# A change to a kernel

A Trainium2 kernel in Tile for eight cores. Each change is traced through the code before it is run; then its result is given, and at the end why.

## The inputs

From the reference program:

~~~python
kernel_name = 'mk_seq_postln_d1_jaxref_r8_e4ae38'
~~~

The reference program's inputs, by name, type and shape, before any split over the cores:

~~~text
L0_attn_hidden_states: bfloat16 [1, 1024, 512]
L0_attn_w_in: bfloat16 [1284, 512]
L0_attn_conv_w: bfloat16 [768, 4]
L0_attn_conv_b: bfloat16 [768]
L0_attn_A_log: bfloat16 [4]
L0_attn_D: bfloat16 [4]
L0_attn_dt_bias: bfloat16 [4]
L0_attn_w_out: bfloat16 [512, 512]
L0_attn_ln1_w: bfloat16 [512]
L0_attn_ln2_w: bfloat16 [512]
L0_attn_gate_w: bfloat16 [1792, 512]
L0_attn_up_w: bfloat16 [1792, 512]
L0_attn_down_w: bfloat16 [512, 1792]
L0_ffn_W_gate: bfloat16 [1376, 512]
L0_ffn_W_up: bfloat16 [1376, 512]
L0_ffn_W_down: bfloat16 [512, 1376]
~~~

## The kernel

This version passes the check below.

~~~python
import numpy as np
from concourse import bass, mybir
AF = mybir.ActivationFunctionType
OP = mybir.AluOpType
BF = mybir.dt.bfloat16
F32 = mybir.dt.float32
ET = mybir.EngineType
EPS = 1e-5
MESH = ("core_a", "core_b", "hbm")
F1, F2 = 1792, 1376
N1, N2 = F1 // 4, F2 // 4
def input_shard_spec():
    rows = (MESH, None)
    quad = (("core_b", "hbm"), "core_a")
    return {
        "L0_attn_gate_w": quad,
        "L0_attn_up_w": quad,
        "L0_attn_down_w": rows,
        "L0_attn_w_out": quad,
        "L0_ffn_W_gate": quad,
        "L0_ffn_W_up": quad,
        "L0_ffn_W_down": rows,
    }
def rank_table():
    tab = np.zeros((8, 128, 64), np.float32)
    for r in range(8):
        t = tab[r, :, :56].reshape(128, 7, 8)
        for j in range(7):
            for k in range(8):
                t[:, j, k] = 1.0 if j < k < r else 0.0
            tab[r, :, 56 + j] = 0.0 if j < r else -30000.0
        tab[r, :, 63] = 1.0 if r else 0.0
    return tab
A1, A2 = 256, 192
B1, B2 = N1 - A1, N2 - A2
def blocks(na, nb):
    out = [(0, i, 128) for i in range(0, 4 * na, 128)]
    return out + [(1, i, min(128, 4 * nb - i)) for i in range(0, 4 * nb, 128)]
BLK1, BLK2 = blocks(A1, B1), blocks(A2, B2)
NA1, NA2 = 4 * A1 // 128, 4 * A2 // 128
GRP1 = [[0, 1, 2, 3], [4, 5, 6, 7], [8, 9, 10, 11], [12, 13]]
GRP2 = [[0, 1, 2], [3, 4, 5], [6, 7, 8], [9, 10]]
def kernel(tc, ins, outs):
    nc = tc.nc
    V, A, G, T = nc.vector, nc.scalar, nc.gpsimd, nc.tensor
    x = ins["L0_attn_hidden_states"][0]
    w_in = ins["L0_attn_w_in"]
    tab_d = nc.inline_tensor(rank_table(), name="rank_tab")
    with tc.sbuf_pool(name="sb", bufs=1) as P, tc.psum_pool(name="ps", bufs=1) as PS, \
            tc.manual_schedule(engines={ET.PE, ET.Activation, ET.DVE, ET.Pool}):
        t = lambda shape, dt, name: P.tile(shape, dt, name=name)
        bank = [PS.tile([128, 512], F32, name=f"bank{i}") for i in range(8)]
        flat = lambda ap: ap.rearrange("p a b -> p (a b)")
        xt = t([128, 512], BF, "xt")
        xh = t([4, 512], BF, "xh")
        wdt = t([4, 512], BF, "wdt")
        wx = t([128, 4, 256], BF, "wx")
        wc = t([128, 4, 512], BF, "wc")
        wz = t([128, 4, 512], BF, "wz")
        cw = t([128, 6, 4], BF, "cw")
        gs_ = t([112, 4, 256], BF, "gs_")
        us_ = t([112, 4, 256], BF, "us_")
        os_ = t([128, 256], BF, "os_")
        ds_ = t([64, F1], BF, "ds_")
        Gs_ = t([86, 4, 256], BF, "Gs_")
        Us_ = t([86, 4, 256], BF, "Us_")
        Ds_ = t([64, F2], BF, "Ds_")
        Dp_ = t([64, F2], BF, "Dp_")
        ln1 = t([128, 4], BF, "ln1")
        ln2 = t([128, 4], BF, "ln2")
        cb = t([128, 768], BF, "cb")
        hv = t([128, 3, 4], BF, "hv")
        tabt = t([128, 64], F32, "tabt")
        row = lambda n: ins[n].rearrange("(o h) -> o h", o=1)
        col = lambda n: ins[n].rearrange("(k p) -> p k", p=128)
        A.preload_act_table_set("natural_log_exp_and_others")
        V.memset(cb[:], 0.0)
        apid = nc.scalar.partition_id()
        A.dma_start(out=xt[:], in_=x[bass.ds(apid * 128, 128), :])
        A.dma_start(out=xh[:], in_=x[bass.ds(((apid + 7) % 8) * 128 + 124, 4), :])
        A.dma_start(out=tabt[:], in_=tab_d[bass.ds(apid, 1)].rearrange("o p f -> (o p) f"))
        A.dma_start(out=cb[0:1], in_=row("L0_attn_conv_b"))
        q = nc.sync
        q.dma_start(out=cw[:], in_=ins["L0_attn_conv_w"].rearrange("(b p) j -> p b j", p=128))
        q.dma_start(out=wdt[:], in_=w_in[1280:1284, :])
        q.dma_start(out=hv[:, 0], in_=row("L0_attn_dt_bias").to_broadcast([128, 4]))
        q.dma_start(out=hv[:, 1], in_=row("L0_attn_A_log").to_broadcast([128, 4]))
        q.dma_start_transpose(out=wx[:], in_=w_in[512:768, :])
        q.dma_start_transpose(out=wc[:], in_=w_in[768:1280, :])
        q.dma_start_transpose(out=wz[:], in_=w_in[0:512, :])
        q.dma_start(out=gs_[:], in_=ins["L0_attn_gate_w"].rearrange("(j p) d -> p j d", p=112))
        q.dma_start(out=us_[:], in_=ins["L0_attn_up_w"].rearrange("(j p) d -> p j d", p=112))
        q.dma_start(out=os_[:], in_=ins["L0_attn_w_out"][:, :])
        q.dma_start(out=ds_[:], in_=ins["L0_attn_down_w"][:, :])
        q.dma_start(out=Gs_[:], in_=ins["L0_ffn_W_gate"].rearrange("(j p) d -> p j d", p=86))
        onesb = t([128, 128], BF, "onesb")
        onesf = t([128, 128], F32, "onesf")
        halfb = t([128, 128], BF, "halfb")
        Ub = t([128, 128], BF, "Ub")
        Lb = t([128, 128], BF, "Lb")
        idb = t([128, 128], BF, "idb")
        idf = t([128, 128], F32, "idf")
        idh = t([128, 128], BF, "idh")
        eps = t([128, 1], F32, "eps")
        nhalf = t([128, 1], F32, "nhalf")
        warm = t([128, 512], BF, "warm")
        V.memset(warm[:], 0.0)
        V.memset(onesf[:], 1.0)
        tri = dict(fill=0.0, base=0)
        G.dma_start(out=ln1[:], in_=col("L0_attn_ln1_w"))
        G.memset(onesb[:], 1.0)
        G.memset(eps[:], EPS)
        G.affine_select(out=idb[:], in_=onesb[:], compare_op=OP.is_equal, pattern=[[-1, 128]], channel_multiplier=1, **tri)
        G.memset(halfb[:], 0.5)
        G.memset(nhalf[:], -0.5)
        G.affine_select(out=idh[:], in_=halfb[:], compare_op=OP.is_equal, pattern=[[-1, 128]], channel_multiplier=1, **tri)
        G.affine_select(out=Ub[:], in_=onesb[:], compare_op=OP.is_ge, pattern=[[1, 128]], channel_multiplier=-1, **tri)
        G.affine_select(out=idf[:], in_=onesf[:], compare_op=OP.is_equal, pattern=[[-1, 128]], channel_multiplier=1, **tri)
        G.affine_select(out=Lb[:], in_=onesb[:], compare_op=OP.is_gt, pattern=[[-1, 128]], channel_multiplier=1, **tri)
        mask = tabt[:, 63:64]
        halfr = halfb[:]
        def heat(n, b=1):
            for _ in range(n):
                T.matmul(bank[b][:], lhsT=warm[:, 0:128], rhs=warm[:], start=True, stop=True, skip_group_check=True)
        def rows_T(src, n, b):
            q = n // 4
            pt = bank[b][:].bitcast(BF)[:, 0:2 * n].rearrange("p (k f) -> p k f", k=2)
            for j in range(4):
                for k in range(2):
                    T.transpose(pt[:, k, j * q:(j + 1) * q], src[:, j, k * 128:(k + 1) * 128], idb[0:q, 0:q])
            return pt
        v4 = lambda ap: ap.rearrange("p (k f) -> p k f", k=4)
        bch = lambda ap: ap.unsqueeze(2).to_broadcast([128, 4, 128])
        rep = lambda ap: ap.unsqueeze(1).to_broadcast([128, 4, 128])
        s0 = t([128, 8], BF, "s0")
        sw = t([128, 256], BF, "sw")
        sA = t([128, 4, A1], BF, "sA")
        sB = t([128, 4, B1], BF, "sB")
        sdA = t([128, NA1, 64], BF, "sdA")
        sdB = t([128, 14 - NA1, 64], BF, "sdB")
        sFA = t([128, 4, A2], BF, "sFA")
        sFB = t([128, 4, B2], BF, "sFB")
        sDA = t([128, NA2, 64], BF, "sDA")
        sDB = t([128, 11 - NA2, 64], BF, "sDB")
        S = t([128, 512], BF, "S")
        g0 = t([128, 8, 8], BF, "g0")
        gw = t([128, 8, 256], BF, "gw")
        gA = t([128, 4, 8, A1], BF, "gA")
        gB = t([128, 4, 8, B1], BF, "gB")
        gdA = t([128, 8, NA1, 64], BF, "gdA")
        gdB = t([128, 8, 14 - NA1, 64], BF, "gdB")
        gFA = t([128, 4, 8, A2], BF, "gFA")
        gFB = t([128, 4, 8, B2], BF, "gFB")
        gDA = t([128, 8, NA2, 64], BF, "gDA")
        gDB = t([128, 8, 11 - NA2, 64], BF, "gDB")
        SA = t([128, 8, 512], BF, "SA")
        fin = t([128, 512], BF, "fin")
        finA = SA
        junk = t([128, 512], BF, "junk")
        junk2 = t([4, 512], BF, "junk2")
        ss1 = t([128, 2], F32, "ss1")
        r1 = t([128, 2], F32, "r1")
        ln1f = t([128, 4], F32, "ln1f")
        ln2f = t([128, 4], F32, "ln2f")
        cwf = t([128, 6, 4], F32, "cwf")
        diag = t([128, 6, 4, 128], BF, "diag")
        def dg(eng, b, js=range(4)):
            for j in js:
                if eng is V:
                    V.tensor_scalar(out=diag[:, b, j], in0=idh[:], scalar1=cwf[:, b, j:j + 1], scalar2=None, op0=OP.mult)
                elif eng is A:
                    A.mul(out=diag[:, b, j], in_=idh[:], mul=cwf[:, b, j:j + 1])
                else:
                    G.tensor_tensor(out=diag[:, b, j], in0=idh[:], in1=cw[:, b, j:j + 1].to_broadcast([128, 128]), op=OP.mult)
        V.memset(ss1[:], 512.0)
        heat(8)
        V.tensor_copy(out=cwf[:], in_=cw[:])
        dg(V, 0)
        dg(V, 1, (0, 1))
        V.tensor_copy(out=ln1f[:], in_=ln1[:])
        A.activation(out=junk[:], in_=xt[:], func=AF.Square, accum_out=ss1[:, 0:1])
        V.scalar_tensor_tensor(out=junk2[:], in0=xh[:], scalar=1.0, in1=xh[:], op0=OP.mult, op1=OP.mult, accum_out=ss1[0:4, 1:2])
        wdtT = t([128, 4, 4], BF, "wdtT")
        wdtp = bank[3][:, 256:288].bitcast(BF)[:, 0:16]
        for k in range(4):
            T.transpose(wdtp[:, k * 4:(k + 1) * 4], wdt[:, k * 128:(k + 1) * 128], idb[0:4, 0:4])
        A.copy(out=flat(wdtT[:]), in_=wdtp)
        A.activation(out=r1[:], in_=ss1[:], func=AF.Ln, scale=1.0 / 512, bias=eps[:])
        A.activation(out=r1[:], in_=r1[:], func=AF.Exp, scale=-0.5)
        dg(G, 1, (2, 3))
        dg(G, 2)
        dg(G, 3)
        dg(G, 4)
        dg(G, 5)
        G.memset(sDB[96:128, 10 - NA2], 0.0)
        xpa, xpb = (bank[b][:, 0:132].bitcast(BF).rearrange("p (k c) -> p k c", k=2) for b in (2, 6))
        xp = [xpa[:, 0], xpa[:, 1], xpb[:, 0], xpb[:, 1]]
        for k in range(4):
            T.transpose(xp[k][:, 4:132], xt[:, k * 128:(k + 1) * 128], idb[:])
            T.transpose(xp[k][:, 0:4], xh[:, k * 128:(k + 1) * 128], idb[0:4, 0:4])
        heat(2)
        xr = t([128, 4, 132], BF, "xr")
        for i, v in ((0, xpa), (1, xpb)):
            V.tensor_tensor(out=xr[:, 2 * i:2 * i + 2], in0=v, in1=ln1[:, 2 * i:2 * i + 2].unsqueeze(2).to_broadcast([128, 2, 132]), op=OP.mult)
        dg1 = t([128, 128], F32, "dg1")
        dgh = t([4, 4], F32, "dgh")
        V.tensor_scalar(out=dg1[:], in0=idf[:], scalar1=r1[:, 0:1], scalar2=None, op0=OP.mult)
        V.tensor_scalar(out=dgh[:], in0=idf[0:4, 0:4], scalar1=r1[0:4, 1:2], scalar2=mask[0:4], op0=OP.mult, op1=OP.mult)
        dtv = t([128, 4], F32, "dtv")
        e1 = t([128, 4], F32, "e1")
        a = t([128, 4], F32, "a")
        eA = t([128, 4], F32, "eA")
        dt = t([128, 4], F32, "dt")
        ahi = t([128, 4], BF, "ahi")
        alo = t([128, 4], BF, "alo")
        u = t([128, 6, 132], BF, "u")
        xbc = t([128, 6, 128], BF, "xbc")
        th = t([128, 6, 128], F32, "th")
        px = bank[4][:, 0:396].rearrange("p (b c) -> p b c", b=3)
        pC = bank[5][:, 0:396].rearrange("p (b c) -> p b c", b=3)
        cx = bank[6][:, 0:256].rearrange("p (b c) -> p b c", b=2)
        cC = bank[7][:].rearrange("p (b c) -> p b c", b=4)
        def proj(dst, w, b, rhs, first):
            for k in range(4):
                T.matmul(dst, lhsT=w[:, k, b * 128:(b + 1) * 128], rhs=rhs[:, k], start=(first and k == 0), stop=(k == 3), skip_group_check=True)
        def conv(dst, b, first):
            T.matmul(dst, lhsT=cb[:, b * 128:(b + 1) * 128], rhs=halfr, start=first, stop=False, skip_group_check=True)
            for j in range(4):
                T.matmul(dst, lhsT=diag[:, b, j], rhs=u[:, b, 1 + j:129 + j], start=False, stop=(j == 3), skip_group_check=True)
        pdt = bank[3][:, 0:4]
        A.activation(out=eA[:], in_=hv[:, 1], func=AF.Exp)
        for k in range(4):
            T.matmul(pdt, lhsT=xr[:, k, 4:132], rhs=wdtT[:, k], start=(k == 0), stop=(k == 3))
        proj(px[:, 0], wx, 0, xr, True)
        proj(px[:, 1], wx, 1, xr, False)
        prb = bank[1][:, 0:132]
        rB1 = t([128, 132], F32, "rB1")
        T.matmul(prb[:, 4:132], lhsT=onesf[:], rhs=dg1[:], start=True, stop=False, skip_group_check=True)
        T.matmul(prb[:, 0:4], lhsT=onesf[0:4, :], rhs=dgh[:], start=False, stop=True, skip_group_check=True)
        V.scalar_tensor_tensor(out=dtv[:], in0=pdt, scalar=r1[:, 0:1], in1=hv[:, 0], op0=OP.mult, op1=OP.add)
        V.scalar_tensor_tensor(out=e1[:], in0=dtv[:], scalar=-1.0, in1=dtv[:], op0=OP.mult, op1=OP.min)
        V.tensor_copy(out=rB1[:], in_=prb)
        V.tensor_tensor(out=u[:, 0:2], in0=px[:, 0:2], in1=rB1[:].unsqueeze(1).to_broadcast([128, 2, 132]), op=OP.mult)
        A.activation(out=e1[:], in_=e1[:], func=AF.Exp)
        A.activation(out=e1[:], in_=e1[:], func=AF.Ln, bias=1.0)
        A.preload_act_table_set("exp_and_others")
        V.scalar_tensor_tensor(out=dt[:], in0=dtv[:], scalar=0.0, in1=e1[:], op0=OP.max, op1=OP.add)
        V.scalar_tensor_tensor(out=a[:], in0=dt[:], scalar=-1.0, in1=eA[:], op0=OP.mult, op1=OP.mult)
        aend = s0[:, 0:8].bitcast(F32)
        heat(3)
        xnT = t([128, 4, 132], BF, "xnT")
        UA = t([128, 2, 4, 128], BF, "UA")
        V.tensor_copy(out=ahi[:], in_=a[:])
        V.tensor_tensor(out=alo[:], in0=a[:], in1=ahi[:], op=OP.subtract)
        V.tensor_tensor(out=xnT[:], in0=xr[:], in1=rB1[:].unsqueeze(1).to_broadcast([128, 4, 132]), op=OP.mult)
        conv(cx[:, 0], 0, True)
        pde, pae = bank[3][:, 8:12], bank[3][:, 16:20]
        conv(cx[:, 1], 1, False)
        for dst, w in ((pae, onesb), (pde, Lb)):
            T.matmul(dst, lhsT=w[:], rhs=ahi[:], start=True, stop=False)
            T.matmul(dst, lhsT=w[:], rhs=alo[:], start=False, stop=True)
        V.tensor_copy(out=aend, in_=pae)
        for b in range(2):
            proj(pC[:, b], wc, b, xnT, b == 0)
        dde = t([128, 4], F32, "dde")
        A.activation(out=flat(th[:, 0:2]), in_=flat(cx), func=AF.Tanh)
        A.activation(out=dde[:], in_=pde, func=AF.Exp)
        V.scalar_tensor_tensor(out=xbc[:, 0:2], in0=th[:, 0:2], scalar=1.0, in1=cx, op0=OP.add, op1=OP.mult)
        V.tensor_tensor(out=dde[:], in0=dde[:], in1=dt[:], op=OP.mult)
        pXB = bank[6][:, 256:384].bitcast(BF)
        T.transpose(pXB[:, 0:128], xbc[:, 0], idb[:])
        T.transpose(pXB[:, 128:256], xbc[:, 1], idb[:])
        proj(pC[:, 2], wc, 2, xnT, False)
        proj(px[:, 2], wc, 3, xnT, True)
        A.copy(out=u[:, 2:5], in_=pC)
        xsT, BT, CT = xbc[:, 0], xbc[:, 1], xbc[:, 2:6]
        cm = tc.collective(replica_groups=[list(range(8))], shared_outs=[g0[:], gw[:], SA[:], gA[:], gB[:], gdA[:], gdB[:]], sems=7)
        cc = cm.__enter__()
        P2, PR, PK = "R p f -> S p R f", "R p f g -> S p R f g", "R p k f -> S p k R f"
        def send(cc, i, dst, src, pat):
            cc.remote_dma_broadcast_einops(dst[:], src[:], remote_sem=cc.sems[i], repeat=pat)
            cc.wait_inc(cc.sems[i], 16, acquire=[dst[:]])
        send(cc, 0, g0, s0, P2)
        G.memset(Us_[0:1, 0, 0:1], 0.0)
        q.dma_start(out=Us_[:], in_=ins["L0_ffn_W_up"].rearrange("(j p) d -> p j d", p=86))
        q.dma_start(out=ln2[:], in_=col("L0_attn_ln2_w"))
        q.dma_start(out=hv[:, 2], in_=row("L0_attn_D").to_broadcast([128, 4]))
        q.dma_start(out=Ds_[:], in_=ins["L0_ffn_W_down"][:, :])
        for i, v in ((0, ahi), (1, alo)):
            G.tensor_tensor(out=UA[:, i], in0=rep(Ub[:]), in1=bch(v[:]), op=OP.mult)
        XB = t([128, 256], BF, "XB")
        V.tensor_copy(out=XB[:], in_=pXB)
        X, Bt = XB[:, 0:128], XB[:, 128:256]
        Xw = t([128, 4, 128], BF, "Xw")
        for h in range(4):
            if h == 3:
                A.mul(out=Xw[:, h], in_=X, mul=dde[:, h:h + 1])
            else:
                V.tensor_scalar(out=Xw[:, h], in0=X, scalar1=dde[:, h:h + 1], scalar2=None, op0=OP.mult)
        V.tensor_copy(out=u[:, 5], in_=px[:, 2])
        heat(1, 2)
        pS = [bank[1], bank[4]]
        T.matmul(pS[0][:, 0:256], lhsT=Bt, rhs=flat(Xw[:, 0:2]), start=True, stop=True)
        T.matmul(pS[1][:, 0:256], lhsT=Bt, rhs=flat(Xw[:, 2:4]), start=True, stop=True)
        for b in range(4):
            conv(cC[:, b], 2 + b, b == 0)
        V.tensor_copy(out=S[:, 0:256], in_=pS[0][:, 0:256])
        A.copy(out=S[:, 256:512], in_=pS[1][:, 0:256])
        send(cc, 2, SA, S, P2)
        po = bank[6][:, 384:512].bitcast(BF)
        for k in range(2):
            T.transpose(po[:, k * 128:(k + 1) * 128], os_[:, k * 128:(k + 1) * 128], idb[:])
        A.activation(out=flat(th[:, 2:6]), in_=bank[7][:], func=AF.Tanh)
        pg = rows_T(gs_, N1, 0)
        mdt = t([128, 4, 128], BF, "mdt")
        pu = rows_T(us_, N1, 5)
        pz = bank[1]
        for b in range(4):
            proj(pz[:, b * 128:(b + 1) * 128], wz, b, xnT[:, :, 4:132], b == 0)
        pcs = bank[2]
        T.matmul(pcs[:], lhsT=onesb[:], rhs=flat(UA[:, 0]), start=True, stop=False)
        T.matmul(pcs[:], lhsT=onesb[:], rhs=flat(UA[:, 1]), start=False, stop=True)
        pD = bank[3]
        T.matmul(pD[:], lhsT=Lb[:], rhs=flat(UA[:, 0]), start=True, stop=False)
        T.matmul(pD[:], lhsT=Lb[:], rhs=flat(UA[:, 1]), start=False, stop=True)
        eD = t([128, 4, 128], BF, "eD")
        ecs = t([128, 4, 128], BF, "ecs")
        A.activation(out=flat(ecs[:]), in_=pcs[:], func=AF.Exp)
        A.copy(out=sw[:], in_=po)
        A.activation(out=flat(eD[:]), in_=pD[:], func=AF.Exp)
        G.tensor_tensor(out=mdt[:], in0=rep(Ub[:]), in1=bch(dt[:]), op=OP.mult)
        send(cc, 3, gw, sw, P2)
        V.scalar_tensor_tensor(out=CT, in0=th[:, 2:6], scalar=1.0, in1=cC, op0=OP.add, op1=OP.mult)
        CE0 = t([128, 4, 128], BF, "CE0")
        V.tensor_tensor(out=CE0[:], in0=CT, in1=ecs[:], op=OP.mult)
        gm = t([128, 4, 7, 8], F32, "gm")
        tab3 = tabt[:, 0:56].rearrange("p (j k) -> p j k", j=7)
        ae = g0[:, :, 0:8].bitcast(F32)
        for h in range(4):
            V.tensor_tensor(out=gm[:, h], in0=tab3, in1=ae[:, :, h].unsqueeze(1).to_broadcast([128, 7, 8]), op=OP.mult)
        gsum = t([128, 4, 7], F32, "gsum")
        V.tensor_reduce(out=gsum[:], in_=gm[:], axis=mybir.AxisListType.X, op=OP.add)
        V.tensor_tensor(out=gsum[:], in0=gsum[:], in1=tabt[:, 56:63].unsqueeze(1).to_broadcast([128, 4, 7]), op=OP.add)
        Gj = t([128, 4, 7], F32, "Gj")
        pA = bank[6]
        T.matmul(pA[:], lhsT=BT, rhs=flat(CT), start=True, stop=True)
        A.activation(out=Gj[:], in_=gsum[:], func=AF.Exp)
        A.copy(out=sA[:, 0:2], in_=pg[:, :, 0:A1])
        V.tensor_copy(out=sA[:, 2:4], in_=pu[:, :, 0:A1])
        CE = t([128, 4, 7, 128], BF, "CE")
        def ce(eng, h, j):
            if eng is A:
                A.mul(out=CE[:, h, j], in_=CE0[:, h], mul=Gj[:, h, j:j + 1])
            else:
                V.tensor_scalar(out=CE[:, h, j], in0=CE0[:, h], scalar1=Gj[:, h, j:j + 1], scalar2=None, op0=OP.mult)
        G.tensor_tensor(out=CE[:, 3], in0=CE0[:, 3].unsqueeze(1).to_broadcast([128, 7, 128]), in1=Gj[:, 3].unsqueeze(2).to_broadcast([128, 7, 128]), op=OP.mult)
        send(cc, 1, gA, sA, PK)
        for j in range(7):
            ce(V, 0, j)
            ce(V, 1, j)
            ce(V if j < 2 else A, 2, j)
        A.preload_act_table_set("silu_and_others")
        ldt = t([128, 4, 128], BF, "ldt")
        G.tensor_tensor(out=ldt[:], in0=eD[:], in1=mdt[:], op=OP.mult)
        hvD = t([128, 4], F32, "hvD")
        Did = t([128, 4, 128], BF, "Did")
        V.tensor_copy(out=hvD[:], in_=hv[:, 2])
        for h in range(4):
            V.tensor_scalar(out=Did[:, h], in0=idb[:], scalar1=hvD[:, h:h + 1], scalar2=None, op0=OP.mult)
        att = t([128, 512], BF, "att")
        V.tensor_tensor(out=att[:], in0=pA[:], in1=flat(ldt[:]), op=OP.mult)
        sz = t([128, 512], BF, "sz")
        A.activation(out=sz[:], in_=pz[:], func=AF.Silu)
        A.copy(out=sB[:, 0:2], in_=pg[:, :, A1:N1])
        A.copy(out=sB[:, 2:4], in_=pu[:, :, A1:N1])
        Dv = Ds_[:].rearrange("p (g f) -> p g f", g=4)
        G.tensor_copy(out=Dp_[:, 0:4 * A2].rearrange("p (g f) -> p g f", g=4), in_=Dv[:, :, 0:A2])
        G.tensor_copy(out=Dp_[:, 4 * A2:].rearrange("p (g f) -> p g f", g=4), in_=Dv[:, :, A2:N2])
        send(cc, 4, gB, sB, PK)
        pd = bank[4][:].bitcast(BF)[:, 0:14 * 64].rearrange("p (f o) -> p f o", o=64)
        for i, (part, f0, m) in enumerate(BLK1):
            base, w = ((0, A1), (A1, B1))[part]
            while m:
                n = min(m, w - f0 % w)
                c0 = f0 // w * N1 + base + f0 % w
                T.transpose(pd[128 - m:128 - m + n, i], ds_[:, c0:c0 + n], idb[0:64, 0:64])
                f0, m = f0 + n, m - n
        pU = rows_T(Us_, N2, 2)
        heat(3, 3)
        pY = bank[7]
        for j in range(7):
            for h in range(4):
                T.matmul(pY[:, h * 128:(h + 1) * 128], lhsT=SA[:, j, h * 128:(h + 1) * 128], rhs=CE[:, h, j], start=(j == 0 and h == 0), stop=False, skip_group_check=True)
        T.matmul(pY[:], lhsT=X, rhs=flat(Did[:]), start=False, stop=False, skip_group_check=True)
        T.matmul(pY[:], lhsT=X, rhs=att[:], start=False, stop=True, skip_group_check=True)
        V.tensor_copy(out=ln2f[:], in_=ln2[:])
        V.tensor_copy(out=sdA[:], in_=pd[:, 0:NA1])
        V.tensor_copy(out=sdB[:], in_=pd[:, NA1:14])
        send(cc, 5, gdA, sdA, PR)
        send(cc, 6, gdB, sdB, PR)
        cm.__exit__(None, None, None)
        pG = rows_T(Gs_, N2, 1)
        A.copy(out=sFA[:, 2:4], in_=pU[:, :, 0:A2])
        A.copy(out=sFB[:, 2:4], in_=pU[:, :, A2:N2])
        pDd = bank[6][:].bitcast(BF)[:, 0:11 * 64].rearrange("p (f o) -> p f o", o=64)
        for i, (part, f0, m) in enumerate(BLK2):
            f0 += part * 4 * A2
            T.transpose(pDd[0:m, i], Dp_[:, f0:f0 + m], idb[0:64, 0:64])
        yT = t([128, 4, 128], BF, "yT")
        V.tensor_tensor(out=flat(yT[:]), in0=pY[:], in1=sz[:], op=OP.mult)
        wo = lambda h, g: gw[:, 4 * (h // 2) + g, (h % 2) * 128:128 + (h % 2) * 128]
        phT = [bank[4 if k < 2 else 3][:, (k % 2) * 128:(k % 2) * 128 + 128] for k in range(4)]
        acc = [bank[2][:, 0:256], bank[5][:, 0:256]]
        def add(v, first=False):
            for i in range(2):
                T.matmul(acc[i], lhsT=idb[:], rhs=v[:, i * 256:(i + 1) * 256], start=first, stop=False, skip_group_check=True)
        for k in range(4):
            T.matmul(phT[k], lhsT=xt[:, k * 128:(k + 1) * 128], rhs=idb[:], start=(k % 2 == 0), stop=False, skip_group_check=True)
        add(xt, True)
        for k in (2, 3, 0, 1):
            for h in range(4):
                T.matmul(phT[k], lhsT=wo(h, k), rhs=yT[:, h], start=False, stop=(h == 3), skip_group_check=True)
        for h in range(4):
            for i in range(2):
                g = 4 * (h // 2) + 2 * i
                T.matmul(acc[i], lhsT=yT[:, h], rhs=gw[:, g:g + 2, (h % 2) * 128:128 + (h % 2) * 128], start=False, stop=(h == 3), skip_group_check=True)
        hT = t([128, 4, 128], BF, "hT")
        for k in (2, 3):
            A.mul(out=hT[:, k], in_=phT[k], mul=ln2f[:, k:k + 1])
        V.tensor_tensor(out=hT[:, 0:2], in0=bank[4][:, 0:256].rearrange("p (k f) -> p k f", k=2), in1=ln2[:, 0:2].unsqueeze(2).to_broadcast([128, 2, 128]), op=OP.mult)
        ss2 = t([128, 2], F32, "ss2")
        for i in range(2):
            A.activation(out=junk[:, 0:256], in_=acc[i], func=AF.Square, accum_out=ss2[:, i:i + 1])
        V.tensor_copy(out=sFA[:, 0:2], in_=pG[:, :, 0:A2])
        V.tensor_copy(out=sFB[:, 0:2], in_=pG[:, :, A2:N2])
        names = []
        def rstd(out, src, scale):
            tmp = t([128, 1], F32, f"rs{len(names)}")
            names.append(0)
            V.tensor_scalar(out=tmp[:], in0=src, scalar1=scale, scalar2=EPS, op0=OP.mult, op1=OP.add)
            G.tensor_tensor(out=out, in0=tmp[:], in1=nhalf[:], op=OP.pow)
        def spread(r, b, name):
            dgr = t([128, 128], F32, name + "d")
            o = t([128, 128], F32, name)
            V.tensor_scalar(out=dgr[:], in0=idf[:], scalar1=r, scalar2=None, op0=OP.mult)
            yield
            T.matmul(bank[b][:, 0:128], lhsT=onesf[:], rhs=dgr[:], start=True, stop=True, skip_group_check=True)
            V.tensor_copy(out=o[:], in_=bank[b][:, 0:128])
            yield o
        def slot(wa, wb, o):
            v = [w[:, o:o + 2].rearrange("p k (a g) f -> p k a (g f)", a=2) for w in (wa, wb)]
            return lambda k, part, f0, m: v[part][:, k % 2, k // 2, f0:f0 + m]
        def glu(raw, nraw, norm, blks, groups, wg, wu, wd, name, hooks):
            nb = len(blks)
            pairs = [(0, 1), (3, 4), (6, 7)]
            gts = []
            st = {}
            def down(gi):
                grp, gt = gts[gi]
                for i, f in enumerate(grp):
                    m = blks[f][2]
                    for c in range(2):
                        T.matmul(acc[c], lhsT=gt[0:m, i], rhs=wd(f, m)[:, 4 * c:4 * c + 4], start=False, stop=(f == nb - 1), skip_group_check=True)
            def mm(gi):
                grp = groups[gi]
                pg, pu = (bank[b] for b in pairs[gi % 3])
                src = raw if gi < nraw else st["norm"]
                for w, pp in ((wg, pg), (wu, pu)):
                    for i, f in enumerate(grp):
                        m = blks[f][2]
                        for k in range(4):
                            T.matmul(pp[0:m, i * 128:(i + 1) * 128], lhsT=w(k, *blks[f]), rhs=src[:, k], start=(i == 0 and k == 0), stop=(k == 3), skip_group_check=True)
            def act(gi):
                grp = groups[gi]
                n = len(grp)
                pg, pu = (bank[b] for b in pairs[gi % 3])
                sg = t([128, 512], BF, f"{name}sg{gi}")
                gt = t([128, 4, 128], BF, f"{name}gt{gi}")
                gf = flat(gt[:])
                m = blks[grp[-1]][2]
                spans = [(0, n, 128)] if m == 128 else [(0, n - 1, 128), (n - 1, n, m)]
                for i0, i1, m in spans:
                    cs = slice(i0 * 128, i1 * 128)
                    if gi < nraw:
                        rB = st["rB"][0:m].unsqueeze(1).to_broadcast([m, i1 - i0, 128])
                        v = lambda ap: ap[0:m, cs].rearrange("p (k f) -> p k f", f=128)
                        gn = t([128, 512], BF, f"{name}gn{gi}")
                        un = t([128, 512], BF, f"{name}un{gi}")
                        V.tensor_tensor(out=v(gn), in0=v(pg), in1=rB, op=OP.mult)
                        A.activation(out=sg[0:m, cs], in_=gn[0:m, cs], func=AF.Silu)
                        V.tensor_tensor(out=v(un), in0=v(pu), in1=rB, op=OP.mult)
                        G.tensor_tensor(out=gf[0:m, cs], in0=un[0:m, cs], in1=sg[0:m, cs], op=OP.mult)
                    else:
                        A.activation(out=sg[0:m, cs], in_=pg[0:m, cs], func=AF.Silu)
                        V.tensor_tensor(out=gf[0:m, cs], in0=pu[0:m, cs], in1=sg[0:m, cs], op=OP.mult)
                gts.append((grp, gt))
            ng = len(groups)
            for gi in range(ng):
                if gi == nraw and nraw == 0:
                    st["norm"] = raw
                elif gi == nraw:
                    st.update(norm())
                    for g in range(nraw):
                        act(g)
                if gi >= 2:
                    if gi >= 3:
                        down(gi - 3)
                mm(gi)
                if gi in hooks:
                    hooks[gi]()
                if gi >= nraw:
                    act(gi)
            for gi in range(max(0, ng - 3), ng):
                down(gi)
        r2 = t([128, 1], F32, "r2")
        V.tensor_tensor(out=ss2[:, 0:1], in0=ss2[:, 0:1], in1=ss2[:, 1:2], op=OP.add)
        rstd(r2[:], ss2[:, 0:1], 1.0 / 512)
        sp = spread(r2[:, 0:1], 7, "rB2")
        sB2 = []
        def norm2():
            rB = sB2[0]
            h2T = t([128, 4, 128], BF, "h2T")
            V.tensor_tensor(out=h2T[:], in0=hT[:], in1=rep(rB[:]), op=OP.mult)
            add(xt)
            return dict(rB=rB, norm=h2T)
        def spread2():
            next(sp)
            sB2.append(next(sp))
        def open2():
            A.copy(out=sDA[:], in_=pDd[:, 0:NA2])
            A.copy(out=sDB[:, 0:10 - NA2], in_=pDd[:, NA2:10])
            A.copy(out=sDB[0:96, 10 - NA2], in_=pDd[0:96, 10])
        glu(hT, 2, norm2, BLK1, GRP1, slot(gA, gB, 0), slot(gA, gB, 2),
            lambda f, m: (gdA[0:m, :, f, :] if f < NA1 else gdB[0:m, :, f - NA1, :]), "m", {0: spread2, 1: open2})
        with tc.collective(replica_groups=[list(range(8))], shared_outs=[gFA[:], gDA[:], gFB[:], gDB[:]], sems=4) as c2:
            send(c2, 0, gFA, sFA, PK)
            send(c2, 1, gDA, sDA, PR)
            send(c2, 2, gFB, sFB, PK)
            send(c2, 3, gDB, sDB, PR)
        A.preload_act_table_set("sqrt_and_others")
        def stats(name):
            bs = t([128, 2, 6], F32, name + "bs")
            mv = t([128, 2], F32, name + "mv")
            sd = t([128, 1], F32, name + "sd")
            r = t([128, 1], F32, name + "r")
            nmr = t([128, 1], F32, name + "nmr")
            for i in range(2):
                V.bn_stats(out=bs[:, i], in_=acc[i])
            V.bn_aggr(out=mv[:], in_=bs[:])
            A.activation(out=sd[:], in_=mv[:, 1:2], func=AF.Sqrt, bias=eps[:])
            V.reciprocal(out=r[:], in_=sd[:])
            V.scalar_tensor_tensor(out=nmr[:], in0=mv[:, 0:1], scalar=-1.0, in1=r[:], op0=OP.mult, op1=OP.mult)
            return mv, r, nmr
        def normed(out, mv, r, nmr):
            V.tensor_scalar(out=out[:, 0:256], in0=acc[0], scalar1=mv[:, 0:1], scalar2=r[:, 0:1], op0=OP.subtract, op1=OP.mult)
            A.activation(out=out[:, 256:512], in_=acc[1], func=AF.Identity, scale=r[:, 0:1], bias=nmr[:])
        heat(8, 6)
        st1 = stats("lnA")
        y1 = t([128, 512], F32, "y1")
        y1h = t([128, 512], BF, "y1h")
        y1l = t([128, 512], BF, "y1l")
        normed(y1h, *st1)
        py = [bank[6][:, 0:128].bitcast(BF), bank[7][:, 0:128].bitcast(BF)]
        for k in range(4):
            T.transpose(py[k // 2][:, k % 2 * 128:k % 2 * 128 + 128], y1h[:, k * 128:(k + 1) * 128], idb[:])
        y1T = t([128, 4, 128], BF, "y1T")
        V.tensor_copy(out=flat(y1T[:, 0:2]), in_=py[0])
        V.tensor_copy(out=flat(y1T[:, 2:4]), in_=py[1])
        normed(y1, *st1)
        A.preload_act_table_set("silu_and_others")
        G.tensor_tensor(out=y1l[:], in0=y1[:], in1=y1h[:], op=OP.subtract)
        def inject():
            add(y1h, True)
            add(y1l)
        glu(y1T, 0, None, BLK2, GRP2, slot(gFA, gFB, 0), slot(gFA, gFB, 2),
            lambda f, m: (gDA[0:m, :, f, :] if f < NA2 else gDB[0:m, :, f - NA2, :]), "f", {1: inject})
        A.preload_act_table_set("sqrt_and_others")
        normed(fin, *stats("lnB"))
        with tc.collective(replica_groups=[list(range(8))], shared_outs=[finA[:]], sems=1) as cc:
            cc.remote_dma_broadcast_einops(finA[:], fin[:], remote_sem=cc.sems[0], repeat="R p f -> S p R f")
            cc.wait_inc(cc.sems[0], 16, acquire=[finA[:]])
        nc.sync.dma_start(out=outs[0][0].rearrange("(r p) d -> p r d", p=128), in_=finA[:])
~~~

## The check

Each version is built for the chip and then run in the instruction-level simulator with its race detector on. The run must end, and the outputs must be finite and agree with the reference within bounds. A version can fail by a data race, a semaphore race, a deadlock, NaN or inf, wrong values, a read of memory that it has not written, or a refusal by the build. The simulator fills memory that was never written with NaN and refuses most reads of bytes that still belong to an earlier tile. Tile gives a tile its slot at its first write; tiles of one tag take their slots in the order in which the code first writes them, while other ready work may be reordered; a deadlock over slots is found when the kernel is built. The race detector takes semaphore waits and drains, with what follows from them, as order. Queue order serves between TensorE's matmuls and transposes, except in the row-tile case below; on another engine it does not order a compute instruction's write after an earlier compute instruction's read, whatever the distance. It also counts as data races, when nothing orders them, two engines on one PSUM bank and 32-partition quadrant, reads included; two matmuls from different row tiles of one tiling mode into one bank and quadrant; and two Pool instructions in which different Q7 cores both read or both write the same 16 partitions, the cores being counted from each operand's start partition. A wait on an engine's compute instruction covers its earlier compute instructions. Most reads of SBUF or PSUM bytes last written under another tensor's name are refused, padding included.

## Change 1, to the kernel above

~~~diff
--- before.py
+++ after.py
@@ -83,8 +83,6 @@
         q = nc.sync
         q.dma_start(out=cw[:], in_=ins["L0_attn_conv_w"].rearrange("(b p) j -> p b j", p=128))
         q.dma_start(out=wdt[:], in_=w_in[1280:1284, :])
-        q.dma_start(out=hv[:, 0], in_=row("L0_attn_dt_bias").to_broadcast([128, 4]))
-        q.dma_start(out=hv[:, 1], in_=row("L0_attn_A_log").to_broadcast([128, 4]))
         q.dma_start_transpose(out=wx[:], in_=w_in[512:768, :])
         q.dma_start_transpose(out=wc[:], in_=w_in[768:1280, :])
         q.dma_start_transpose(out=wz[:], in_=w_in[0:512, :])
@@ -112,6 +110,8 @@
         G.memset(eps[:], EPS)
         G.affine_select(out=idb[:], in_=onesb[:], compare_op=OP.is_equal, pattern=[[-1, 128]], channel_multiplier=1, **tri)
         G.memset(halfb[:], 0.5)
+        G.dma_start(out=hv[:, 0], in_=row("L0_attn_dt_bias").to_broadcast([128, 4]))
+        G.dma_start(out=hv[:, 1], in_=row("L0_attn_A_log").to_broadcast([128, 4]))
         G.memset(nhalf[:], -0.5)
         G.affine_select(out=idh[:], in_=halfb[:], compare_op=OP.is_equal, pattern=[[-1, 128]], channel_multiplier=1, **tri)
         G.affine_select(out=Ub[:], in_=onesb[:], compare_op=OP.is_ge, pattern=[[1, 128]], channel_multiplier=-1, **tri)
@@ -173,7 +173,7 @@
                 else:
                     G.tensor_tensor(out=diag[:, b, j], in0=idh[:], in1=cw[:, b, j:j + 1].to_broadcast([128, 128]), op=OP.mult)
         V.memset(ss1[:], 512.0)
-        heat(8)
+        heat(7)
         V.tensor_copy(out=cwf[:], in_=cw[:])
         dg(V, 0)
         dg(V, 1, (0, 1))
@@ -191,13 +191,14 @@
         dg(G, 2)
         dg(G, 3)
         dg(G, 4)
-        dg(G, 5)
         G.memset(sDB[96:128, 10 - NA2], 0.0)
         xpa, xpb = (bank[b][:, 0:132].bitcast(BF).rearrange("p (k c) -> p k c", k=2) for b in (2, 6))
         xp = [xpa[:, 0], xpa[:, 1], xpb[:, 0], xpb[:, 1]]
-        for k in range(4):
-            T.transpose(xp[k][:, 4:132], xt[:, k * 128:(k + 1) * 128], idb[:])
-            T.transpose(xp[k][:, 0:4], xh[:, k * 128:(k + 1) * 128], idb[0:4, 0:4])
+        for i in (0, 2):
+            for k in (i, i + 1):
+                T.transpose(xp[k][:, 4:132], xt[:, k * 128:(k + 1) * 128], idb[:])
+            for k in (i, i + 1):
+                T.transpose(xp[k][:, 0:4], xh[:, k * 128:(k + 1) * 128], idb[0:4, 0:4])
         heat(2)
         xr = t([128, 4, 132], BF, "xr")
         for i, v in ((0, xpa), (1, xpb)):
@@ -229,6 +230,7 @@
                 T.matmul(dst, lhsT=diag[:, b, j], rhs=u[:, b, 1 + j:129 + j], start=False, stop=(j == 3), skip_group_check=True)
         pdt = bank[3][:, 0:4]
         A.activation(out=eA[:], in_=hv[:, 1], func=AF.Exp)
+        dg(A, 5)
         for k in range(4):
             T.matmul(pdt, lhsT=xr[:, k, 4:132], rhs=wdtT[:, k], start=(k == 0), stop=(k == 3))
         proj(px[:, 0], wx, 0, xr, True)
@@ -286,8 +288,7 @@
         q.dma_start(out=ln2[:], in_=col("L0_attn_ln2_w"))
         q.dma_start(out=hv[:, 2], in_=row("L0_attn_D").to_broadcast([128, 4]))
         q.dma_start(out=Ds_[:], in_=ins["L0_ffn_W_down"][:, :])
-        for i, v in ((0, ahi), (1, alo)):
-            G.tensor_tensor(out=UA[:, i], in0=rep(Ub[:]), in1=bch(v[:]), op=OP.mult)
+        G.tensor_tensor(out=UA[:, 0], in0=rep(Ub[:]), in1=bch(ahi[:]), op=OP.mult)
         XB = t([128, 256], BF, "XB")
         V.tensor_copy(out=XB[:], in_=pXB)
         X, Bt = XB[:, 0:128], XB[:, 128:256]
@@ -306,17 +307,13 @@
             conv(cC[:, b], 2 + b, b == 0)
         V.tensor_copy(out=S[:, 0:256], in_=pS[0][:, 0:256])
         A.copy(out=S[:, 256:512], in_=pS[1][:, 0:256])
+        V.tensor_tensor(out=UA[:, 1], in0=rep(Ub[:]), in1=bch(alo[:]), op=OP.mult)
         send(cc, 2, SA, S, P2)
         po = bank[6][:, 384:512].bitcast(BF)
         for k in range(2):
             T.transpose(po[:, k * 128:(k + 1) * 128], os_[:, k * 128:(k + 1) * 128], idb[:])
         A.activation(out=flat(th[:, 2:6]), in_=bank[7][:], func=AF.Tanh)
-        pg = rows_T(gs_, N1, 0)
         mdt = t([128, 4, 128], BF, "mdt")
-        pu = rows_T(us_, N1, 5)
-        pz = bank[1]
-        for b in range(4):
-            proj(pz[:, b * 128:(b + 1) * 128], wz, b, xnT[:, :, 4:132], b == 0)
         pcs = bank[2]
         T.matmul(pcs[:], lhsT=onesb[:], rhs=flat(UA[:, 0]), start=True, stop=False)
         T.matmul(pcs[:], lhsT=onesb[:], rhs=flat(UA[:, 1]), start=False, stop=True)
@@ -326,13 +323,17 @@
         eD = t([128, 4, 128], BF, "eD")
         ecs = t([128, 4, 128], BF, "ecs")
         A.activation(out=flat(ecs[:]), in_=pcs[:], func=AF.Exp)
-        A.copy(out=sw[:], in_=po)
-        A.activation(out=flat(eD[:]), in_=pD[:], func=AF.Exp)
+        pg = rows_T(gs_, N1, 0)
+        pu = rows_T(us_, N1, 5)
+        pz = bank[1]
+        for b in range(4):
+            proj(pz[:, b * 128:(b + 1) * 128], wz, b, xnT[:, :, 4:132], b == 0)
         G.tensor_tensor(out=mdt[:], in0=rep(Ub[:]), in1=bch(dt[:]), op=OP.mult)
-        send(cc, 3, gw, sw, P2)
-        V.scalar_tensor_tensor(out=CT, in0=th[:, 2:6], scalar=1.0, in1=cC, op0=OP.add, op1=OP.mult)
-        CE0 = t([128, 4, 128], BF, "CE0")
-        V.tensor_tensor(out=CE0[:], in0=CT, in1=ecs[:], op=OP.mult)
+        hvD = t([128, 4], F32, "hvD")
+        Did = t([128, 4, 128], BF, "Did")
+        V.tensor_copy(out=hvD[:], in_=hv[:, 2])
+        for h in range(4):
+            V.tensor_scalar(out=Did[:, h], in0=idb[:], scalar1=hvD[:, h:h + 1], scalar2=None, op0=OP.mult)
         gm = t([128, 4, 7, 8], F32, "gm")
         tab3 = tabt[:, 0:56].rearrange("p (j k) -> p j k", j=7)
         ae = g0[:, :, 0:8].bitcast(F32)
@@ -342,11 +343,15 @@
         V.tensor_reduce(out=gsum[:], in_=gm[:], axis=mybir.AxisListType.X, op=OP.add)
         V.tensor_tensor(out=gsum[:], in0=gsum[:], in1=tabt[:, 56:63].unsqueeze(1).to_broadcast([128, 4, 7]), op=OP.add)
         Gj = t([128, 4, 7], F32, "Gj")
+        V.scalar_tensor_tensor(out=CT, in0=th[:, 2:6], scalar=1.0, in1=cC, op0=OP.add, op1=OP.mult)
+        CE0 = t([128, 4, 128], BF, "CE0")
+        V.tensor_tensor(out=CE0[:], in0=CT, in1=ecs[:], op=OP.mult)
         pA = bank[6]
         T.matmul(pA[:], lhsT=BT, rhs=flat(CT), start=True, stop=True)
         A.activation(out=Gj[:], in_=gsum[:], func=AF.Exp)
-        A.copy(out=sA[:, 0:2], in_=pg[:, :, 0:A1])
-        V.tensor_copy(out=sA[:, 2:4], in_=pu[:, :, 0:A1])
+        A.copy(out=sw[:], in_=po)
+        A.activation(out=flat(eD[:]), in_=pD[:], func=AF.Exp)
+        send(cc, 3, gw, sw, P2)
         CE = t([128, 4, 7, 128], BF, "CE")
         def ce(eng, h, j):
             if eng is A:
@@ -354,19 +359,17 @@
             else:
                 V.tensor_scalar(out=CE[:, h, j], in0=CE0[:, h], scalar1=Gj[:, h, j:j + 1], scalar2=None, op0=OP.mult)
         G.tensor_tensor(out=CE[:, 3], in0=CE0[:, 3].unsqueeze(1).to_broadcast([128, 7, 128]), in1=Gj[:, 3].unsqueeze(2).to_broadcast([128, 7, 128]), op=OP.mult)
-        send(cc, 1, gA, sA, PK)
         for j in range(7):
             ce(V, 0, j)
             ce(V, 1, j)
             ce(V if j < 2 else A, 2, j)
+            if j == 1:
+                V.tensor_copy(out=sA[:, 2:4], in_=pu[:, :, 0:A1])
+        A.copy(out=sA[:, 0:2], in_=pg[:, :, 0:A1])
         A.preload_act_table_set("silu_and_others")
         ldt = t([128, 4, 128], BF, "ldt")
         G.tensor_tensor(out=ldt[:], in0=eD[:], in1=mdt[:], op=OP.mult)
-        hvD = t([128, 4], F32, "hvD")
-        Did = t([128, 4, 128], BF, "Did")
-        V.tensor_copy(out=hvD[:], in_=hv[:, 2])
-        for h in range(4):
-            V.tensor_scalar(out=Did[:, h], in0=idb[:], scalar1=hvD[:, h:h + 1], scalar2=None, op0=OP.mult)
+        send(cc, 1, gA, sA, PK)
         att = t([128, 512], BF, "att")
         V.tensor_tensor(out=att[:], in0=pA[:], in1=flat(ldt[:]), op=OP.mult)
         sz = t([128, 512], BF, "sz")
~~~

### Trace

1. Hunks in order.
 - (a) `hv[:, 0]` and `hv[:, 1]` loads leave the `q` queue and are issued from `G` after `G.memset(halfb...)`.
 - (b) `heat(8)` becomes `heat(7)`, bank 1.
 - (c) `dg(G, 5)` is removed; the `xp` transposes are regrouped in pairs, banks 2 and 6.
 - (d) `dg(A, 5)` is added after the `eA` activation; it writes `diag[:, 5, 0..3]`.
 - (e) `UA[:, 0]` stays on `G`; `UA[:, 1]` moves to `V`, after the two `S` copies.
 - (f) `pg` (bank 0), `pu` (bank 5) and `pz` (bank 1) move behind `pcs` and `pD` (banks 2 and 3).
 - (g) `A.copy(out=sw[:], in_=po)`, the `eD` activation and `send(cc, 3, ...)` move behind the `pA` matmul (bank 6) and the `Gj` activation.
 - (h) `hvD`/`Did` move up; `CT` and `CE0` move behind the `gsum` chain.
 - (i) The `sA` copies move into and behind the `ce` loop; `send(cc, 1, ...)` moves behind `ldt`.

2. Hunk (a). Are the new loads legal and waited for? `ln1` already loads from `G` by `G.dma_start`. The readers are `A.activation(out=eA[:], in_=hv[:, 1]...)` and the `dtv` instruction, both written later, on tracked accesses of tile `hv`. The `q` load of `hv[:, 2]` writes other columns. Tile emits the semaphores, so this closes.

3. Hunk (b). One warm-up matmul fewer in bank 1. `prb` later opens that bank with `start=True`, so no value rests on the count.

4. Hunk (c), transposes. For i=0 the order is k=0 wide, k=1 wide, k=0 narrow, k=1 narrow, all in `xpa` (bank 2). For i=2 the same is done in `xpb` (bank 6). Wide outputs are columns 4..131 and narrow ones 0..3, in runs of 128 and 4 two-byte elements starting on 4-byte boundaries (k=1 starts at 264 bytes, and at 272 for its column 4). The Trainium skill states that a two-byte transpose writes aligned pairs and overwrites whatever the flags, so the order among disjoint columns changes no value. Every operand starts at partition 0, so no different row-tile position appears. All 132 columns of each block are still written before `xr` is computed.

5. Hunk (d). `dg(A, 5)` runs `A.mul(out=diag[:, 5, j], in_=idh[:], mul=cwf[:, 5, j:j+1])` for j=0..3. `cwf` is written in full by `V.tensor_copy(out=cwf[:], in_=cw[:])`, and `idh` by the Pool select; both come earlier. The pointer form is the one used for `Xw[:, 3]`. The first reader is `conv(cC[:, 3], 5, False)`, later in the code. Neither input waits on anything behind this place on `A`, so there is no cycle.

6. Hunk (e). `V.tensor_tensor(out=UA[:, 1], in0=rep(Ub[:]), in1=bch(alo[:]))` has SBUF operands, all starting at partition 0. Its place on `V` is after `S[:, 0:256]`, which waits for the `pS[0]` matmul. The first reader is the second `pcs` matmul, later on the PE. The PE reaches `pS` without needing `UA[:, 1]`, so no cycle forms. Both halves of `UA` are written before `pcs` and `pD`.

7. Hunk (f). Bank 0 had no earlier user. Bank 5 held `pC`, read by `A.copy(out=u[:, 2:5], in_=pC)` before. Bank 1 held `pS[0]`, read by the `V` copy of `S`. Those readers are earlier in the code, so the new writes can be held behind them. The later readers of `pg`, `pu` and `pz` still follow their matmuls.

8. Hunk (g). What does bank 6 hold when `sw` is copied? The view is `po = bank[6][:, 384:512].bitcast(BF)`, 256 two-byte columns in bytes 1536..2047 of the bank. The two `T.transpose(po[:, ...], os_...)` calls fill it with the transposed `w_out` shard. In the passing order, `A.copy(out=sw[:], in_=po)` comes before `pA = bank[6]; T.matmul(pA[:], lhsT=BT, rhs=flat(CT), start=True, stop=True)`.
 In the changed order the lines read: `CT`, `CE0`, `T.matmul(pA[:], ...)`, `A.activation(out=Gj[:] ...)`, `A.copy(out=sw[:], in_=po)`.
 `pA[:]` is [128, 512] F32, the whole bank, bytes 0..2047. It covers `po` completely.

9. Could the copy still run before the matmul? Tile derives dependencies from the order in which accesses are written, and PE and Activation are under `manual_schedule`. The copy is now a read after the `pA` write to the same tile, so it waits for the matmul. No line between the transposes and the matmul saves `po` elsewhere, and no second transpose of `os_` follows. This is therefore an ordered read of the wrong data rather than a race. The bytes are written and belong to the same tile `bank6`, so no unwritten or foreign-name read arises.

10. What values arrive in `sw`? Columns 384..511 of `pA` are the products of `BT` with head 3 of `CT`, in fp32. Read as bfloat16, each word yields its high half, an ordinary number, and its low half, which is mantissa bits 15..0 taken as sign, exponent and fraction. A sum of 128 products of bfloat16 numbers of varied size fills those low bits nearly at random. An exponent field of all ones then comes up about once in 256. With 128 × 128 low halves per core, roughly 64 entries of `sw` are NaN or infinite, and many more are enormous.

11. Where does it go? `send(cc, 3, gw, sw, P2)` broadcasts `sw` to all eight cores. `wo(h, k)` and `gw[:, g:g + 2, ...]` feed `phT` and `acc`. A NaN in a contraction operand reaches every output row that uses its column, so `acc`, then `ss2`, `r2` and `hT`, become NaN. Nothing later clears it: `y1h` and `y1l` are computed from this `acc`, and `inject` adds them into the `acc` that `normed(fin, ...)` reads.

12. Remaining hunks. `Did` now comes earlier but needs only `hv[:, 2]` and `idb`, both issued before. `CE0` still precedes `CE`, and `Gj` still precedes `ce`. Both halves of `sA` are written before `send(cc, 1, ...)`: `V` writes 2:4 at j=1 and `A` writes 0:2 after the loop. Semaphore indices 0, 2, 3, 1 keep their order and stay separate. `gsum` waits on `g0`, whose send precedes it on every core, so no cross-core cycle appears. `att` still reads an intact `pA`.

13. Weighing. The one fault found is certain on every schedule: the `pA` matmul overwrites `po` before `sw` reads it. The accesses are ordered, so no race is expected. The result is either finite wrong weights or NaN; the low halves of 16384 fp32 words per core make NaN or infinity far likelier. The forecast is a failure by NaN or inf, with wrong values as the lesser possibility.

Verdict before the run: it produces NaN or inf (chance of passing: 2 in 100).

### Result

The version produced NaN or inf.

~~~text
concourse.bass_interp.WorkerFailure: Worker process crashed during simulation: 4 (exit code 1), 5 (exit code 1), 6 (exit code 1), 7 (exit code 1), 8 (exit code 1)
Worker 4 raised bass_rust.NonfiniteError: bank6_108 has 65 nan elements, 0.1983642578125%
(The other workers' errors are in this exception's `raised`, and on stderr.)
~~~

## Trying a fix

Steps 8 to 10 found this fault. The message's `bank6` is the bank that `po` and `pA` share; its 65 NaN elements are 0.198% of 128 × 256 two-byte values, the shape of `po`, close to step 10's 64. The `sw` copy must precede the `pA` matmul.

~~~diff
--- before.py
+++ after.py
@@ -347,8 +347,8 @@
         CE0 = t([128, 4, 128], BF, "CE0")
         V.tensor_tensor(out=CE0[:], in0=CT, in1=ecs[:], op=OP.mult)
+        A.copy(out=sw[:], in_=po)
         pA = bank[6]
         T.matmul(pA[:], lhsT=BT, rhs=flat(CT), start=True, stop=True)
         A.activation(out=Gj[:], in_=gsum[:], func=AF.Exp)
-        A.copy(out=sw[:], in_=po)
         A.activation(out=flat(eD[:]), in_=pD[:], func=AF.Exp)
         send(cc, 3, gw, sw, P2)
~~~

With the copy written first, it reads the transposed `os_`, and the `pA` matmul waits for that read. On Activation the copy now stands between `ecs` and `Gj` and needs only the two earlier transposes, so no cycle forms. `send(cc, 3, ...)` stays after it, and no storage or semaphore count changes. The remaining risk is a second fault in the other moved lines; their banks and waits, recounted, show none. Chance of passing: 91 in 100.

The patched version passed the check.

The run confirms that the patched version passes the check; it was not run on a chip. The patch cures the fault: `sw` again takes the transposed `os_`. It gives up one part of the change, the copy's place behind `Gj` on Activation, while `eD` and the send stay late. By the code (not run), moving the `pA` matmul below the copy would also mend it and keep that place. The other hunks passed together; no run tested one alone.

## Why change 1 failed

The rule comes from the code: `po` and `pA` are views of one bank that share bytes, so the last reader of `po` has to be written before the `pA` matmul. Tile orders accesses as they are written; it keeps a read behind whichever write precedes it and does not know which value was meant. Before the change, `sw` was copied ahead of `pA`, and the matmul was held until that read was done.

On a chip the harm is the same by the code (not run): the ordered copy takes product bits as weights and `send(cc, 3, gw, sw, P2)` gives them to all eight cores.

The trace in hindsight. Steps 8 and 9 decided it and hold. Step 10 rested on the assumption that the low mantissa bits are nearly random, which the count in the message supports. Step 13's open choice between finite wrong values and NaN is settled as NaN, found in bank 6 itself; the spread through `gw` to `acc` in step 11 does not show in the one error printed, worker 4's. The pass of the patched version, which keeps the other hunks, agrees with the closings in steps 2 to 7 and 12.

To carry over. When a read, such as a PSUM evacuation copy, is moved later, list every view of that storage and check that no write that stands between the producer and the read's new place changes the bytes it reads.
